# A change to a kernel

A Trainium2 kernel in Tile. Each change is traced through the code before it is run; then its result is given, and at the end why.

## The inputs

From the reference program:

~~~python
kernel_name = 'mk_seq_preln_d1_jaxref_r4_3aadac'
_drawn_inputs = setup_inputs
def setup_inputs(seed: int=0):
    np.random.seed(seed)
    _w = jnp.asarray
    def _L0_attn_setup():
        import jax, jax.numpy as jnp
        import numpy as np
        B, S, D = (4, 256, 512)
        H, G = (16, 2)
        HD = D // H
        def rotate_half(x):
            x1, x2 = (x[..., :x.shape[-1] // 2], x[..., x.shape[-1] // 2:])
            return jnp.concatenate([-x2, x1], axis=-1)
        key = jax.random.key(seed)
        ks = jax.random.split(key, 9)
        scale = 0.02
        return {'x': jax.random.normal(ks[0], (B, S, D), jnp.float32), 'wq': jax.random.normal(ks[1], (D, D), jnp.float32) * scale, 'bq': jnp.zeros((D,), jnp.float32), 'wk': jax.random.normal(ks[2], (D, G * HD), jnp.float32) * scale, 'bk': jnp.zeros((G * HD,), jnp.float32), 'wv': jax.random.normal(ks[3], (D, G * HD), jnp.float32) * scale, 'bv': jnp.zeros((G * HD,), jnp.float32), 'wo': jax.random.normal(ks[4], (D, D), jnp.float32) * scale, 'bo': jnp.zeros((D,), jnp.float32)}
    _L0_attn_in = _L0_attn_setup()
    def _L0_ffn_setup():
        import jax, jax.numpy as jnp
        import numpy as np
        E4M3_MAX = 448.0
        def _quant_e4m3(t):
            amax = jnp.max(jnp.abs(t)).astype(jnp.float32)
            scale = jnp.maximum(amax / E4M3_MAX, 1e-12)
            fp8 = (t.astype(jnp.float32) / scale).astype(jnp.float8_e4m3fn)
            return (fp8, scale)
        def _scaled_mm(a_fp8, b_fp8, sa, sb):
            acc = jnp.matmul(a_fp8.astype(jnp.float32), b_fp8.astype(jnp.float32))
            return (acc * (sa * sb)).astype(jnp.bfloat16)
        key = jax.random.key(seed)
        k1, k2 = jax.random.split(key)
        x = jax.random.normal(k1, (4, 512, 512), dtype=jnp.bfloat16)
        weight = (jax.random.normal(k2, (512, 512), dtype=jnp.bfloat16) * 0.02).astype(jnp.bfloat16)
        return {'x': x, 'weight': weight}
    _L0_ffn_in = _L0_ffn_setup()
    _d = {'L0_attn_x': _L0_attn_in['x'], 'L0_attn_wq': _L0_attn_in['wq'], 'L0_attn_bq': _L0_attn_in['bq'], 'L0_attn_wk': _L0_attn_in['wk'], 'L0_attn_bk': _L0_attn_in['bk'], 'L0_attn_wv': _L0_attn_in['wv'], 'L0_attn_bv': _L0_attn_in['bv'], 'L0_attn_wo': _L0_attn_in['wo'], 'L0_attn_bo': _L0_attn_in['bo'], 'L0_ffn_weight': _L0_ffn_in['weight']}
    _x0 = _d['L0_attn_x']
    _d['L0_attn_x'] = jax.random.normal(jax.random.fold_in(jax.random.key(seed), 1), (2, 2048, 512), dtype=_x0.dtype)
    del _x0
    return _d
def setup_inputs(seed=0):
    import zlib
    import numpy as np
    out = dict(_drawn_inputs(seed))
    spreads = {'L0_attn_bq': (0.0, 0.8),
     'L0_attn_bk': (0.0, 0.8),
     'L0_attn_bv': (0.0, 0.1),
     'L0_attn_bo': (0.0, 0.1)}
    factors = {'L0_attn_wq': 8.0, 'L0_attn_wk': 8.0, 'L0_attn_wv': 8.0}
    for name, (base, spread) in spreads.items():
        noise = np.random.default_rng([zlib.crc32(name.encode()), seed]).standard_normal(out[name].shape)
        drawn = base * np.exp(spread * noise) if base else spread * noise
        out[name] = jnp.asarray(drawn.astype(out[name].dtype))
    for name, factor in factors.items():
        out[name] = (out[name] * factor).astype(out[name].dtype)
    return out
~~~

## The kernel

This version passes the check below.

~~~python
from contextlib import ExitStack
import concourse.bass as bass
import concourse.tile as tile
from concourse import bass_isa, mybir
from concourse._compat import with_exitstack
from concourse.masks import make_identity
F32 = mybir.dt.float32
F32R = mybir.dt.float32r
BF16 = mybir.dt.bfloat16
U32 = mybir.dt.uint32
AF = mybir.ActivationFunctionType
ALU = mybir.AluOpType
AX = mybir.AxisListType
P = 128
HEADS = 16
GROUPS = 2
HD = 32
TB = 512
NT = TB // P
EPS = 1e-5
E4M3_MAX = 448.0
@with_exitstack
def preln_attn_fp8_ffn_kernel(
    ctx: ExitStack,
    tc: tile.TileContext,
    x: bass.AP,
    wq: bass.AP,
    bq: bass.AP,
    wk: bass.AP,
    bk: bass.AP,
    wv: bass.AP,
    bv: bass.AP,
    wo: bass.AP,
    bo: bass.AP,
    w_ffn: bass.AP,
    cos_t: bass.AP,
    sin_t: bass.AP,
    rot_t: bass.AP,
    out: bass.AP,
):
    nc = tc.nc
    B, S, D = x.shape
    NB = S // TB
    NTS = S // P
    NKB = S // TB
    DC = D // P
    NBLK = B * NB
    QUADS = HEADS // 4
    KD = GROUPS * HD
    SCALE = 1.0 / HD
    HB = 256
    HT = HB // P
    HALVES = TB // HB
    ROUND = 4
    ROUNDS = NTS // ROUND
    LEAD = 4
    ON_PE, ON_DVE, OTHER = "PE", "DVE", "other"
    LATER = "later"
    BACK = HB
    const = ctx.enter_context(tc.tile_pool(name="const", bufs=1))
    xpool = ctx.enter_context(tc.tile_pool(name="x", bufs=3))
    keys = ctx.enter_context(tc.tile_pool(name="keys", bufs=1))
    wide = ctx.enter_context(tc.tile_pool(name="wide", bufs=1))
    ppool = ctx.enter_context(tc.tile_pool(name="p", bufs=4))
    papool = ctx.enter_context(tc.tile_pool(name="pa", bufs=4))
    w2 = ctx.enter_context(tc.tile_pool(name="w2", bufs=6))
    cs = ctx.enter_context(tc.tile_pool(name="cs", bufs=1))
    small = ctx.enter_context(tc.tile_pool(name="small", bufs=4))
    dram = ctx.enter_context(tc.tile_pool(name="dram", bufs=1, space=bass.MemoryType.DRAM))
    ps_t = ctx.enter_context(tc.tile_pool(name="ps_t", bufs=1, space=bass.MemoryType.PSUM))
    ps_s = ctx.enter_context(tc.tile_pool(name="ps_s", bufs=1, space=bass.MemoryType.PSUM))
    ps_av = ctx.enter_context(tc.tile_pool(name="ps_av", bufs=1, space=bass.MemoryType.PSUM))
    def t2(name, dtype=F32):
        return w2.tile([P, TB], dtype, tag="w2", name=name)
    spread = [0]
    S_BANKS = 3
    s_next = [0]
    lent = [S_BANKS - 1]
    def s_bank():
        if s_next[0] == lent[0]:
            s_next[0] = (s_next[0] + 1) % S_BANKS
        tag = f"s{s_next[0]}"
        s_next[0] = (s_next[0] + 1) % S_BANKS
        return tag
    def bank(name, dtype=F32):
        shape = [P, TB * 4 // mybir.dt.size(dtype)] if dtype != F32 else [P, TB]
        if attending[0]:
            if lent[0] is None:
                lent[0] = s_next[0]
            return ps_s.tile(shape, dtype, tag=f"s{lent[0]}", name=name)
        if name[:2] in ("pk", "pq"):
            pool, tag = (ps_av, "av") if name[1] == "k" else (ps_s, f"s{S_BANKS - 1}")
            return pool.tile(shape, dtype, tag=tag, name=name)
        spread[0] += 1
        return ps_t.tile(shape, dtype, tag="EO"[spread[0] % 2], name=name)
    def give_back():
        if attending[0] and lent[0] is not None:
            s_next[0] = (lent[0] + 1) % S_BANKS
            lent[0] = None
    x_in = x.rearrange("b (n t p) d -> (b n) p t d", t=NT, p=P)
    y_out = out.rearrange("b (n t p) d -> (b n) p t d", t=NT, p=P)
    def load_x(n, name):
        t = xpool.tile([P, NT, D], F32, tag="x", name=f"x_{name}_{n}")
        nc.sync.dma_start(t, x_in[n])
        return t
    x_kv = {0: load_x(0, "kv")}
    wkv_sb = const.tile([P, DC, 2 * KD], F32, tag="wkv", name="wkv_sb")
    nc.scalar.dma_start(wkv_sb[:, :, :KD], wk.rearrange("(c p) n -> p c n", p=P))
    nc.scalar.dma_start(wkv_sb[:, :, KD:], wv.rearrange("(c p) n -> p c n", p=P))
    bkv_sb = const.tile([2 * KD, 1], F32, tag="bkv", name="bkv_sb")
    bq_sb = const.tile([P, DC], F32, tag="bq", name="bq_sb")
    with nc.allow_non_contiguous_dma(reason="biases onto partitions"):
        nc.scalar.dma_start(bkv_sb[:KD], bk.rearrange("(p o) -> p o", o=1))
        nc.scalar.dma_start(bkv_sb[KD:], bv.rearrange("(p o) -> p o", o=1))
    rot_sb = const.tile([P, P], F32, tag="rot", name="rot_sb")
    nc.scalar.dma_start(rot_sb, rot_t)
    attending = [False]
    def load_tables(n):
        blk = n % NB
        if attending[0] or n == 0:
            csb = cs.tile([P, 2, TB], F32, tag="cs", name=f"cs_{n}")
        else:
            csb = papool.tile([P, 2, TB], F32, tag="pa", name=f"cs_{n}")
        nc.sync.dma_start(csb[:, 0, :], cos_t[:, blk * TB : (blk + 1) * TB])
        nc.sync.dma_start(csb[:, 1, :], sin_t[:, blk * TB : (blk + 1) * TB])
        return csb
    tables = {0: load_tables(0)}
    x_kv[1] = load_x(1, "kv")
    wq_sb = const.tile([P, DC, D], F32, tag="wq", name="wq_sb")
    nc.scalar.dma_start(wq_sb, wq.rearrange("(c p) n -> p c n", p=P))
    with nc.allow_non_contiguous_dma(reason="biases onto partitions"):
        nc.scalar.dma_start(bq_sb, bq.rearrange("(c p) -> p c", p=P))
    tables[1] = load_tables(1)
    x_kv[2] = load_x(2, "kv")
    wo_sb = const.tile([P, DC, D], F32, tag="wo", name="wo_sb")
    ident = const.tile([P, P], F32, tag="ident", name="ident")
    make_identity(nc, ident)
    ident_bf = const.tile([P, P], BF16, tag="ident_bf", name="ident_bf")
    nc.vector.tensor_copy(ident_bf, ident)
    neg_half = const.tile([P, NT], F32, tag="neg_half", name="neg_half")
    nc.gpsimd.memset(neg_half, -0.5)
    ones = const.tile([P, HD], F32, tag="ones", name="ones")
    nc.gpsimd.memset(ones, 1.0)
    sel = const.tile([P, 4, P], F32R, tag="sel", name="sel")
    nc.gpsimd.memset(sel.bitcast(F32), 0.0)
    for j in range(4):
        nc.gpsimd.memset(sel[j * HD : j * HD + 2, j, :].bitcast(F32), -1.0)
    mrow = const.tile([P, HB], F32R, tag="mrow", name="mrow")
    nc.gpsimd.memset(mrow.bitcast(F32), 0.0)
    def layernorm_stats(src, mean, rstd, name, tiles=range(NT)):
        stats = small.tile([P, NT, 6], F32, tag="stats", name=f"stats_{name}")
        mv = small.tile([P, NT, 2], F32, tag="mv", name=f"mv_{name}")
        for i in tiles:
            yield ON_DVE
            nc.vector.bn_stats(stats[:, i, :], src[:, i, :])
            nc.vector.bn_aggr(mv[:, i, :], stats[:, i, :])
        at = slice(tiles[0], tiles[-1] + 1)
        var = small.tile([P, NT], F32, tag="var", name=f"var_{name}")
        engine = nc.gpsimd if attending[0] else nc.vector
        engine.tensor_scalar(var[:, at], mv[:, at, 1], EPS, None, ALU.add)
        engine.tensor_copy(mean[:, at], mv[:, at, 0])
        nc.gpsimd.tensor_tensor(rstd[:, at], var[:, at], neg_half[:, at], ALU.pow)
        if attending[0]:
            yield LATER
            yield OTHER
            yield LATER
    def quantized_scale(amax, scale, inv, name):
        across = bank(f"across_{name}")
        nc.tensor.transpose(across[:1, :P], amax, ident)
        whole = small.tile([1, 1], F32, tag="whole", name=f"whole_{name}")
        nc.vector.tensor_reduce(whole, across[:1, :P], AX.X, ALU.max)
        give_back()
        down = bank(f"down_{name}")
        nc.tensor.matmul(down[:, :1], sel[:1, 0, :].bitcast(F32), whole, start=True, stop=True)
        nc.vector.tensor_scalar(scale, down[:, :1], -1.0 / E4M3_MAX, 1e-12, ALU.mult, ALU.max)
        give_back()
        nc.vector.reciprocal(inv, scale)
    def round_e4m3(dst, v, magic):
        nc.vector.tensor_scalar(
            magic.bitcast(U32), v.bitcast(U32), 0x7F800000, None, ALU.bitwise_and
        )
        nc.vector.tensor_scalar(magic, magic, 2.0**-6, 1.5 * 2.0**20, ALU.max, ALU.mult)
        yield ON_DVE
        nc.vector.tensor_tensor(v, v, magic, ALU.add)
        nc.vector.tensor_tensor(dst, v, magic, ALU.subtract)
    def halves(src, rows, name):
        hi = t2(f"hi_{name}", F32R)
        lo = t2(f"lo_{name}", F32R)
        nc.scalar.copy(hi[:rows], src)
        nc.gpsimd.tensor_tensor(lo[:rows], src, hi[:rows].bitcast(F32), ALU.subtract)
        return hi, lo
    mean1 = const.tile([P, NBLK, NT], F32, tag="mean1", name="mean1")
    rstd1 = const.tile([P, NBLK, NT], F32, tag="rstd1", name="rstd1")
    def normalized(n, xt, xnT, name):
        def normalize(i):
            if attending[0]:
                xn = t2(f"xn_{name}_{i}")
                nc.scalar.activation(
                    xn, xt[:, i, :], AF.Identity, bias=neg_mean[:, i : i + 1]
                )
                nc.scalar.activation(xn, xn, AF.Copy, scale=rstd1[:, n, i : i + 1])
                return xn
            else:
                xn = ppool.tile([P, 2, TB], F32, tag="p", name=f"xn_{name}_{i}")[:, 0, :]
            nc.vector.tensor_scalar(
                xn,
                xt[:, i, :],
                mean1[:, n, i : i + 1],
                rstd1[:, n, i : i + 1],
                ALU.subtract,
                ALU.mult,
            )
            return xn
        if attending[0]:
            neg_mean = small.tile([P, NT], F32, tag="neg_mean", name=f"neg_mean_{name}")
            nc.scalar.mul(neg_mean, mean1[:, n, :], -1.0)
        for i in range(0, NT, 2):
            xn = {}
            for h in (i, i + 1):
                yield OTHER if attending[0] else ON_DVE
                xn[h] = normalize(h)
            for h in (i, i + 1):
                yield ON_PE
                tp = bank(f"tp_{name}_{h}")
                for c in range(DC):
                    nc.tensor.transpose(
                        tp[:, c * P : (c + 1) * P], xn[h][:, c * P : (c + 1) * P], ident
                    )
                nc.scalar.copy(
                    xnT[:, :, h * P : (h + 1) * P], tp.rearrange("p (c t) -> p c t", c=DC)
                )
                give_back()
    def product(dst, lhs, rhs, chunks=DC):
        for c in range(chunks):
            yield ON_PE
            nc.tensor.matmul(dst, lhs(c), rhs(c), start=(c == 0), stop=(c == chunks - 1))
    sign = const.tile([P, 1], F32, tag="sign", name="sign")
    nc.vector.tensor_reduce(sign, rot_sb, AX.X, ALU.add)
    nc.vector.tensor_scalar(sign, sign, -1.0, None, ALU.mult)
    def swapped(q, rows, name):
        t = t2(f"sw_{name}")
        half = HD // 2
        for at in range(0, rows, half):
            to = at ^ half
            nc.sync.dma_start(t[to : to + half, :], q[at : at + half, :])
        return t
    def rotate(t, csb, rows):
        nc.vector.scalar_tensor_tensor(
            t[:rows], t[:rows], sign[:rows], csb[:rows, 1, :], ALU.mult, ALU.mult
        )
    def rotated(q, csb, name):
        yield ON_PE
        r = bank(f"r_{name}")
        nc.tensor.matmul(r, rot_sb, q, start=True, stop=True)
        yield ON_DVE
        u = t2(f"u_{name}")
        nc.vector.tensor_tensor(u, r, csb[:, 1, :], ALU.mult)
        return u
    def rope(dst, q, u, rows, csb):
        nc.gpsimd.tensor_tensor(q[:rows], q[:rows], csb[:rows, 0, :], ALU.mult)
        nc.gpsimd.tensor_tensor(dst, u[:rows], q[:rows], ALU.add)
    stacked = {
        what: keys.tile([P, GROUPS, S], F32R, tag=what, name=what) for what in ("kS", "dkS")
    }
    halves_far = {
        (what, b): dram.tile([KD, 2, S], F32, tag=f"{what}_far_{b}", name=f"{what}_far_{b}")
        for what in ("kS", "dkS")
        for b in range(B)
    }
    vX = {}
    kx = const.tile([KD, BACK + TB], F32, tag="kx", name="kx")
    def stack(dst, src):
        for r, part in enumerate(src):
            nc.sync.dma_start(dst(slice(r * HD, (r + 1) * HD)).bitcast(F32), part)
    def fetch_keys(what, b, g):
        far = halves_far[what, b]
        stack(
            lambda rows: stacked[what][rows, g, :],
            [far[g * HD : (g + 1) * HD, h, :] for h in (0, 0, 1, 1)],
        )
    xnT_far = {
        n: dram.tile([P, DC, TB], F32, tag=f"xnT_far_{n}", name=f"xnT_far_{n}")
        for n in range(1, NBLK)
    }
    def load_xnT(n):
        t = xpool.tile([P, DC, TB], F32, tag="x", name=f"xnT_q_{n}")
        nc.sync.dma_start(t, xnT_far[n])
        return t
    def project_kv(n, xt, xnT, csb):
        b, blk = divmod(n, NB)
        yield from layernorm_stats(xt, mean1[:, n, :], rstd1[:, n, :], f"1_{n}")
        yield from normalized(n, xt, xnT, f"kv_{n}")
        if n > 0:
            nc.sync.dma_start(xnT_far[n], xnT)
        if b not in vX:
            vX[b] = wide.tile([P, NTS, GROUPS, HD], F32, tag="vX", name=f"vX_{b}", bufs=2)
        pk = bank(f"pk_{n}")
        yield from product(pk, lambda c: wkv_sb[:, c, :], lambda c: xnT[:, c, :])
        if blk == 0:
            nc.gpsimd.memset(kx[:, :BACK], 0.0)
        else:
            nc.gpsimd.tensor_copy(kx[:, :BACK], kx[:, TB:])
        kv = t2(f"kv_{n}")
        nc.scalar.activation(kv, pk, AF.Identity, bias=bkv_sb)
        give_back()
        if attending[0]:
            u = swapped(kv, KD, f"k_{n}")
        else:
            u = yield from rotated(kv, csb, f"k_{n}")
        yield ON_PE
        tv = bank(f"tv_{n}")
        for i in range(NT):
            nc.tensor.transpose(tv[:, i * P : (i + 1) * P], kv[:, i * P : (i + 1) * P], ident)
        nc.scalar.copy(
            vX[b][:, blk * NT : (blk + 1) * NT, :, :].rearrange("p i g d -> p i (g d)"),
            tv.rearrange("p (i k) -> p i k", i=NT)[:, :, KD:],
        )
        give_back()
        if attending[0]:
            beside.insert(0, Job(stack_keys(n, kv, u, csb), due=step[0] + 2))
        else:
            yield from stack_keys(n, kv, u, csb)
    def stack_keys(n, kv, u, csb):
        b, blk = divmod(n, NB)
        if attending[0]:
            yield ON_DVE
            rotate(u, csb, KD)
        rope(kx[:, BACK:], kv, u, KD, csb)
        if attending[0]:
            table_users[0] -= 1
        cols = slice(blk * TB, (blk + 1) * TB)
        for what in ("kS", "dkS"):
            yield OTHER
            if what == "kS":
                src = kx[:, BACK:]
            else:
                src = t2(f"dk_{n}")[:KD]
                nc.gpsimd.tensor_tensor(src, kx[:, BACK:], kx[:, :TB], ALU.subtract)
            if attending[0]:
                yield LATER
                yield OTHER
            far = halves_far[what, b]
            for h, part in enumerate(halves(src, KD, f"{what}_{n}")):
                nc.sync.dma_start(far[:, h, cols], part[:KD].bitcast(F32))
            if b == 0:
                far = far.rearrange("(g d) h t -> d h g t", g=GROUPS)
                stack(
                    lambda rows: stacked[what][rows, :, cols],
                    [far[:, h, :, cols] for h in (0, 0, 1, 1)],
                )
        keys_done.add(n)
    keys_done = set()
    table_users = [0]
    q_raw = {}
    def project_q(n, xnT, csb):
        for m in range(QUADS):
            pq = bank(f"pq_{n}_{m}")
            yield from product(
                pq, lambda c, m=m: wq_sb[:, c, m * P : (m + 1) * P], lambda c: xnT[:, c, :]
            )
            raw = wide.tile([P, TB], F32, tag="q", name=f"q_{n}_{m}", bufs=QUADS + 1)
            nc.scalar.activation(raw, pq, AF.Identity, bias=bq_sb[:, m : m + 1])
            give_back()
            if attending[0]:
                u = swapped(raw, P, f"q_{n}_{m}")
                beside.insert(0, Job(turn(n, m, raw, u, csb), due=step[0] + 2))
            else:
                u = yield from rotated(raw, csb, f"q_{n}_{m}")
                rope(raw, raw, u, P, csb)
                q_raw[n, m] = raw
                table_users[0] -= attending[0]
    def turn(n, m, raw, u, csb):
        yield ON_DVE
        rotate(u, csb, P)
        rope(raw, raw, u, P, csb)
        table_users[0] -= 1
        q_raw[n, m] = raw
    quads = [(n, quad) for n in range(NBLK) for quad in range(QUADS)]
    units = [(k, half) for k in range(len(quads)) for half in range(HALVES)]
    qst = {}
    landing = []
    def stack_queries(k):
        n, quad = quads[k]
        hi, lo = halves(q_raw.pop((n, quad)), P, f"q_{n}_{quad}")
        qst[k] = wide.tile([P, 4, TB], F32R, tag="qst", name=f"qst_{k}", bufs=2)
        far = dram.tile([P, 2, TB], F32, tag=f"q_far_{k % 2}", name=f"q_far_{k}")
        for h, part in enumerate((hi, lo)):
            nc.sync.dma_start(far[:, h, :], part.bitcast(F32))
        far = far.rearrange("(j d) h t -> d h j t", j=4)
        read = lambda: stack(
            lambda rows: qst[k][rows, :, :], [far[:, h, :, :] for h in (0, 1, 0, 1)]
        )
        if attending[0]:
            landing.append(read)
        else:
            read()
    def batch(k):
        return quads[k][0] // NB
    def group(k):
        return quads[k][1] // (QUADS // GROUPS)
    split = []
    def split_maxima():
        if split:
            mview, mx = split.pop()
            nc.gpsimd.tensor_tensor(
                mview[:, :, :, 1], mx, mview[:, :, :, 0].bitcast(F32), ALU.subtract
            )
    def scores_for_maxima():
        for u, (k, half) in enumerate(units):
            part = small.tile([P, HT, 4, NKB], F32, tag="part", name=f"part_{u}", bufs=3)
            order = [(i, kb) for i in range(HT) for kb in range(NKB)]
            for i, kb in order if u else sorted(order, key=lambda at: at[1]):
                for j in range(4):
                    s = ps_s.tile([P, TB], F32, tag=s_bank(), name=f"s_{u}_{i}_{kb}_{j}")
                    at = (half * HT + i) * P
                    nc.tensor.matmul(
                        s,
                        qst[k][:, j, at : at + P],
                        stacked["kS"][:, group(k), kb * TB : (kb + 1) * TB],
                        start=True,
                        stop=True,
                    )
                    nc.vector.tensor_reduce(part[:, i, j, kb : kb + 1], s, AX.X, ALU.max)
                    if j == 1:
                        yield u
                if (i, kb) == (HT - 1, NKB - 1):
                    mview = mrow.rearrange("p (i j r) -> p i j r", i=HT, j=4)
                    mx = small.tile([P, HT, 4], F32, tag="mx", name=f"mx_{u}")
                    nc.vector.tensor_reduce(mx, part, AX.X, ALU.max)
                    nc.scalar.copy(mview[:, :, :, 0], mx)
                    split.append((mview, mx))
                yield u
    maxima = {}
    def gather_maxima(u, tp):
        split_maxima()
        for i in range(HT):
            nc.tensor.transpose(
                tp[:, i * P : (i + 1) * P], mrow[:, i * P : (i + 1) * P].bitcast(F32), ident
            )
        mT = wide.tile([P, HB], F32R, tag="mT", name=f"mT_{u}")
        nc.scalar.copy(mT, tp[:, :HB])
        maxima[u] = mT
    mean2 = const.tile([P, NBLK, NT], F32, tag="mean2", name="mean2")
    rstd2 = const.tile([P, NBLK, NT], F32, tag="rstd2", name="rstd2")
    amax2 = const.tile([P, NBLK * NT], F32, tag="amax2", name="amax2")
    y_far = [
        dram.tile([P, NT, D], F32, tag=f"y_far_{n}", name=f"y_far_{n}") for n in range(NBLK - 2)
    ]
    y_near = {}
    def add_bias(xt):
        rows = bo.partition_broadcast(P).unsqueeze(1).broadcast_to([P, NT, D])
        nc.gpsimd.dma_start(out=xt, in_=rows, accum_op=ALU.add)
    def add_output(n, xt, attn, i, dims=range(DC)):
        po = bank(f"po_{n}_{i}_{dims[0]}")
        yield from product(
            po,
            lambda c: attn[:, dims[c], i * P : (i + 1) * P],
            lambda c: wo_sb[:, dims[c], :],
            len(dims),
        )
        yield ON_DVE
        nc.vector.tensor_tensor(xt[:, i, :], po, xt[:, i, :], ALU.add)
        give_back()
    def second_norm(n, xt, tiles=range(NT)):
        yield from layernorm_stats(
            xt, mean2[:, n, :], rstd2[:, n, :], f"2_{n}_{tiles[0]}", tiles
        )
        ends = small.tile([P, NT, 2], F32, tag="ends", name=f"ends_{n}_{tiles[0]}")
        for i in tiles:
            for e, op in enumerate((ALU.max, ALU.min)):
                yield ON_DVE
                nc.vector.tensor_reduce(ends[:, i, e : e + 1], xt[:, i, :], AX.X, op)
        at = slice(tiles[0], tiles[-1] + 1)
        yield ON_DVE
        for e in range(2):
            end = ends[:, at, e]
            nc.gpsimd.tensor_tensor(end, end, mean2[:, n, at], ALU.subtract)
            nc.gpsimd.tensor_tensor(end, end, rstd2[:, n, at], ALU.mult)
        yield LATER
        yield ON_DVE
        nc.vector.tensor_reduce(
            amax2[:, n * NT + tiles[0] : n * NT + tiles[-1] + 1],
            ends[:, at, :],
            AX.X,
            ALU.max,
            apply_absolute_value=True,
        )
    def finish_block(n, attn):
        yield OTHER
        xt = x_res.pop(n)
        for i in range(NT):
            yield from add_output(n, xt, attn, i)
        if n < len(y_far):
            nc.sync.dma_start(y_far[n], xt)
        else:
            y_near[n] = xt
        beside.append(Job(ending(second_norm(n, xt), f"res_{n}")))
        if n == NBLK - 2:
            fetch_y(0, xpool, "x")
            fetch_y(1, wide, "xnT")
            fetch_y(3, wide, "attn", bufs=2)
    def finish_most(n, xt, attn):
        yield OTHER
        for i in range(NT):
            yield from add_output(n, xt, attn, i, range(DC - 1))
    def finish_rest(n, xt, attn, half):
        yield OTHER
        tiles = range(half * HT, (half + 1) * HT)
        for i in tiles:
            yield from add_output(n, xt, attn, i, range(DC - 1, DC))
        beside.append(Job(second_norm(n, xt, tiles)))
        y_near[n] = xt
    def fetch_y(n, pool, tag, **more):
        y_near[n] = pool.tile([P, NT, D], F32, tag=tag, name=f"y_{n}", **more)
        nc.sync.dma_start(y_near[n], y_far[n])
    def fetch_y_over_keys(n, what, g):
        y_near[n] = stacked[what][:, g, :].bitcast(F32).rearrange("p (i d) -> p i d", i=NT)
        nc.sync.dma_start(y_near[n], y_far[n])
    w_scale = const.tile([P, 1], F32, tag="w_scale", name="w_scale")
    wT = const.tile([P, DC, D], BF16, tag="wT", name="wT")
    def prepare_weight(w_all):
        w = [w_all[:, o, :] for o in range(DC)]
        wmax = small.tile([P, DC], F32, tag="wmax", name="wmax")
        for o in range(DC):
            yield ON_DVE
            nc.vector.tensor_reduce(
                wmax[:, o : o + 1], w[o], AX.X, ALU.max, apply_absolute_value=True
            )
        wmax1 = small.tile([P, 1], F32, tag="wmax1", name="wmax1")
        nc.vector.tensor_reduce(wmax1, wmax, AX.X, ALU.max)
        yield LATER
        yield ON_PE
        inv = const.tile([P, 1], F32, tag="winv", name="winv")
        quantized_scale(wmax1, w_scale, inv, "w")
        for o in range(DC):
            yield ON_DVE
            v = t2(f"w_scaled_{o}")
            nc.vector.tensor_scalar(v, w[o], inv, None, ALU.mult)
            magic = t2(f"w_magic_{o}")
            yield from round_e4m3(w[o], v, magic)
            yield ON_PE
            tp = bank(f"wtp_{o}", BF16)[:, :D].rearrange("p (c t) -> p c t", c=DC)
            for c in range(DC):
                nc.tensor.transpose(tp[:, c, :], w[o][:, c * P : (c + 1) * P], ident_bf)
            nc.scalar.copy(wT[:, :, o * P : (o + 1) * P], tp)
            give_back()
    def run(steps):
        for _ in steps:
            pass
    def wide_block(tag, name, bufs=1):
        return wide.tile([P, DC, TB], F32, tag=tag, name=name, bufs=bufs)
    def together(*runs):
        live = list(runs)
        while live:
            for steps, n in list(live):
                for _ in range(n):
                    if next(steps, "end") == "end":
                        live.remove((steps, n))
                        break
    def first(steps, n):
        for _ in range(n):
            if next(steps, "end") == "end":
                return
            yield
    FRONT = 1 + 3 * NT
    MIDDLE = DC + 1
    QUERIES = DC + 2
    scores = scores_for_maxima()
    PART = HT * 2
    with tc.manual_schedule():
        xnT = {
            0: wide_block("xnT", "xnT_kv_0"),
            1: wide_block("attn", "xnT_kv_1", 2),
            2: wide_block("attn", "xnT_kv_2", 2),
            3: wide_block("qst", "xnT_kv_3", 2),
        }
        kv = {n: project_kv(n, x_kv[n], xnT[n], tables[n]) for n in (0, 1)}
        q0 = project_q(0, xnT[0], tables[0])
        run(first(kv[0], FRONT))
        together((kv[0], 1), (first(kv[1], FRONT), 2))
        x_kv[3] = load_x(3, "kv")
        kv[2] = project_kv(2, x_kv[2], xnT[2], load_tables(2))
        queries = first(q0, 1 + QUERIES)
        together((kv[1], 1), (queries, 1), (first(kv[2], FRONT), 2))
        assert (0, 0) in q_raw
        stack_queries(0)
        nc.sync.dma_start(wo_sb, wo.rearrange("(c p) n -> p c n", p=P))
        queries = first(q0, QUERIES)
        together((kv[2], 1), (queries, 1))
        kv[3] = project_kv(3, x_kv[3], xnT[3], load_tables(3))
        together((first(kv[3], FRONT), 2), (first(scores, PART), 1))
        together((first(kv[3], MIDDLE), 1), (first(scores, PART), 1))
        together((kv[3], 1), (first(scores, PART), 1))
        run(first(scores, PART))
        gather_maxima(0, ps_s.tile([P, TB], F32, tag=s_bank(), name="mtp_0"))
    attending[0] = True
    class Job:
        def __init__(self, steps, kind=None, due=0, tables=False):
            self.steps = steps
            self.tables = tables
            self.due = due
            self.kind = kind
            if kind is None:
                self.step()
        def waits(self):
            return self.tables and table_users[0] > 0
        def step(self):
            if self.kind is not None:
                self.tables = False
            self.kind = next(self.steps, None)
            if self.kind == LATER:
                self.due = step[0] + 1
                self.kind = next(self.steps)
    step = [0]
    NEVER = 10**9
    queue = [Job(q0, ON_PE)]
    owner = [queue[0]]
    table_users[0] = QUADS - sum((0, m) in q_raw or m == 0 for m in range(QUADS))
    beside = []
    finishing = []
    attn_of = {}
    def fill(kind, pieces=1):
        for _ in range(pieces):
            ready = [job for job in queue if job.due <= step[0] and not job.waits()]
            if lent[0] is not None:
                ready = [job for job in ready if job is owner[0]]
            able = [
                (jobs, job)
                for jobs, some in ((finishing, finishing[:1]), (queue, ready), (beside, beside))
                for job in some
                if job.kind in (kind, OTHER) and job.due <= step[0]
            ]
            if able:
                do(*able[0])
    def do(jobs, job):
        held = lent[0]
        job.step()
        if held is None and lent[0] is not None:
            owner[0] = job
        if job.kind is None:
            jobs.remove(job)
    without_x = {}
    x_res = {}
    x_taken, x_done, x_asked = [], set(), set()
    def advance():
        ready = [job for job in queue if job.due < NEVER and not job.waits()]
        if lent[0] is not None:
            ready = [owner[0]]
        for jobs, some in ((queue, ready), (beside, list(beside))):
            for job in some[:1]:
                do(jobs, job)
    def take_x(name):
        while len(x_taken) >= 3 and x_taken[-3] not in x_done:
            advance()
        x_taken.append(name)
    def ending(steps, name):
        yield from steps
        x_done.add(name)
    def later(project, n, x, *makes):
        yield OTHER
        made = [make() for make in makes]
        table_users[0] = QUADS if project is project_q else 1
        csb = load_tables(n)
        yield from project(n, x, *made, csb)
    unbiased, biased = [], set()
    def stack_next(u):
        k, half = units[u]
        n, quad = quads[k]
        if half == 0:
            if k + 1 < len(quads) and k + 1 not in qst:
                while quads[k + 1] not in q_raw:
                    advance()
                stack_queries(k + 1)
        b = batch(k)
        if b + 1 < B and n == (b + 1) * NB - 1 and quad == 2 and half == 1:
            while (b + 2) * NB - 1 not in keys_done:
                advance()
            fetch_keys("kS", b + 1, 0)
            fetch_keys("dkS", b + 1, 0)
        if b > 0 and n == b * NB and quad == 0 and half == 0:
            fetch_keys("kS", b, 1)
            fetch_keys("dkS", b, 1)
    def ask(u):
        k, half = units[u]
        for m in unbiased:
            add_bias(x_res[m])
            biased.add(m)
            if m in without_x:
                without_x.pop(m).due = step[0] + 2
        unbiased.clear()
        n, quad = quads[k]
        if half == 0 and quad == 0:
            if NB + n < NBLK:
                m = NB + n
                take_x(f"kv_{m}")
                make = lambda m=m: wide_block("xnT", f"xnT_kv_{m}")
                steps = later(project_kv, m, load_x(m, "kv"), make)
                queue.append(Job(ending(steps, f"kv_{m}"), due=step[0] + 2, tables=True))
            if n + 1 < NBLK:
                take_x(f"q_{n + 1}")
                steps = later(project_q, n + 1, load_xnT(n + 1))
                queue.append(Job(ending(steps, f"q_{n + 1}"), due=step[0] + 2, tables=True))
            if n == NBLK - 2:
                take_x("w")
                w_all = xpool.tile([P, DC, D], BF16, tag="x", name="w_ffn")
                nc.sync.dma_start(w_all, w_ffn.rearrange("(c p) k -> p c k", p=P))
                queue.append(Job(ending(prepare_weight(w_all), "w"), due=step[0] + 2))
        soon = len(queue) <= 2 and u % (QUADS * HALVES) > 0 or n == NBLK - 1
        free = len(x_taken) < 3 or x_taken[-3] in x_done
        if n > 0 and n - 1 not in x_asked and soon and (free or len(queue) <= 1):
            x_asked.add(n - 1)
            take_x(f"res_{n - 1}")
            x_res[n - 1] = load_x(n - 1, "res")
            unbiased.append(n - 1)
            if n == NBLK - 1:
                take_x(f"res_{n}")
                x_res[n] = load_x(n, "res")
                unbiased.append(n)
        if n == NBLK - 1 and quad == 3 and half == 0:
            fetch_y_over_keys(4, "kS", 0)
            fetch_y_over_keys(5, "dkS", 0)
    def finish_heads(u, both, sums):
        k, half = units[u]
        n, quad = quads[k]
        nc.scalar.copy(both[:, 1, :], sums)
        for c in range(HB // P):
            yield ON_DVE
            piece = both[:, 1, c * P : (c + 1) * P]
            nc.vector.reciprocal(piece, piece)
        nc.gpsimd.tensor_tensor(
            attn_of[n][:, quad, half * HB : (half + 1) * HB], both[:, 0, :], both[:, 1, :], ALU.mult
        )
        if n == NBLK - 1:
            if quad == QUADS - 2 and half == HALVES - 1:
                queue.append(Job(finish_most(n, x_res[n], attn_of[n])))
            elif quad == QUADS - 1:
                queue.append(Job(finish_rest(n, x_res[n], attn_of[n], half)))
        elif quad == QUADS - 1 and half == HALVES - 1:
            job = Job(finish_block(n, attn_of.pop(n)))
            if n not in biased:
                job.due = NEVER
                without_x[n] = job
            queue.append(job)
    def columns(u, chunks, probs, av):
        k, half = units[u]
        for kc, p in zip(chunks, probs):
            if kc == NTS - 2 and u + 1 < len(units):
                tp = ps_t.tile([P, 4 * HB], F32, tag="E", name=f"mtp_{u + 1}")
                gather_maxima(u + 1, tp)
            for j in range(4):
                nc.tensor.matmul(
                    av[j * HD : (j + 1) * HD, :],
                    vX[batch(k)][:, kc, group(k), :],
                    p[:, j, :],
                    start=(kc == 0),
                    stop=(kc == NTS - 1),
                    tile_position=(0, j * HD),
                    skip_group_check=True,
                )
    def sum_up(dst, parts, start, stop):
        for i, part in enumerate(parts):
            for j in range(4):
                nc.tensor.matmul(
                    dst[j * HD : (j + 1) * HD, :],
                    ones,
                    part[:, j, :],
                    start=start and i == 0,
                    stop=stop and i == len(parts) - 1,
                    tile_position=(0, j * HD),
                    skip_group_check=True,
                )
    def add_pair(u, kc, a, b):
        far = kc % ROUND == 2
        pa = papool.tile(
            [P, 4, HB],
            F32,
            tag="pa" if far else "pair",
            name=f"pa_{u}_{kc}",
            bufs=4 if far else 2,
        )
        nc.gpsimd.tensor_tensor(pa, a, b, ALU.add)
        return pa
    def probabilities(u, T, kc):
        k, half = units[u]
        if kc < 2:
            for j in range(4):
                nc.tensor.matmul(
                    T[:, j, :],
                    sel[:, j, :],
                    maxima[u],
                    start=(j % 2 == 0),
                    stop=True,
                    skip_group_check=True,
                )
        for j in range(0, 4, 2):
            nc.tensor.matmul(
                T[:, j : j + 2, :],
                stacked["dkS"][:, group(k), kc * P : (kc + 1) * P],
                qst[k][:, j : j + 2, half * HB : (half + 1) * HB],
                start=False,
                stop=True,
                skip_group_check=True,
            )
        p = ppool.tile([P, 4, HB], F32, tag="p", name=f"p_{u}_{kc}")
        nc.scalar.activation(p, T, AF.Exp, scale=SCALE)
        return p
    with tc.manual_schedule():
        for _ in range(LEAD):
            next(scores)
        for u, (k, half) in enumerate(units):
            n, quad = quads[k]
            if half == 0 and quad == 0:
                attn_of[n] = wide.tile(
                    [P, QUADS, TB], F32, tag="attn", name=f"attn_{n}", bufs=2
                )
            stack_next(u)
            banks = [
                ps_t.tile([P, 4, HB], F32, tag="EO"[parity], name=f"T_{u}_{parity}")
                for parity in range(2)
            ]
            far_sums = []
            whole = u == len(units) - 1
            ending_soon = u >= len(units) - 2
            pieces = 2 if ending_soon else 1
            for r in range(ROUNDS):
                chunks = list(range(r * ROUND, (r + 1) * ROUND))
                step[0] += 1
                while r == 1 and landing:
                    landing.pop()()
                if r == 2:
                    ask(u)
                last = r == ROUNDS - 1
                next(scores, None)
                probs = [probabilities(u, banks[kc % 2], kc) for kc in chunks[:2]]
                pair = add_pair(u, chunks[0], *probs)
                next(scores, None)
                if r > 0:
                    fill(ON_PE, pieces)
                probs.append(probabilities(u, banks[0], chunks[2]))
                next(scores, None)
                probs.append(probabilities(u, banks[1], chunks[3]))
                if ending_soon:
                    fill(ON_DVE)
                if not (last and whole):
                    far_sums.append(add_pair(u, chunks[2], *probs[2:]))
                    nc.gpsimd.dma_start(out=far_sums[r], in_=pair, accum_op=ALU.add)
                if r == 2:
                    nc.gpsimd.dma_start(out=far_sums[1], in_=far_sums[0], accum_op=ALU.add)
                fill(ON_PE, pieces)
                next(scores, None)
                split_maxima()
                fill(ON_DVE, 3 if finishing else 2)
                if r == 0:
                    avs = ps_av.tile([P, 2, HB], F32, tag="av", name=f"avs_{u}")
                columns(u, chunks, probs, avs[:, 0, :])
                if u > 0 and r == 0:
                    sum_up(avs[:, 1, :], far_before[1:3], False, False)
                elif u > 0 and r == 1:
                    sum_up(avs[:, 1, :], far_before[3:], False, True)
                    finishing.append(Job(finish_heads(u - 1, both, avs[:, 1, :])))
            both = w2.tile([P, 2, HB], F32, tag="both", name=f"both_{u}", bufs=1)
            nc.scalar.copy(both[:, 0, :], avs[:, 0, :])
            far_before = far_sums
        sums = ps_s.tile([P, TB], F32, tag=s_bank(), name="sums_last")[:, :HB]
        sum_up(sums, [pair, *probs[2:], *far_sums[1:]], True, True)
        finishing.append(Job(finish_heads(u, both, sums)))
        fetch_y_over_keys(2, "kS", 1)
        attending[0] = False
        for jobs in (finishing, queue, beside):
            while jobs:
                jobs[0].step()
                if jobs[0].kind is None:
                    jobs.pop(0)
    xmax = small.tile([P, 1], F32, tag="xmax", name="xmax")
    nc.vector.tensor_reduce(xmax, amax2, AX.X, ALU.max)
    x_scale = small.tile([P, 1], F32, tag="x_scale", name="x_scale")
    x_inv = small.tile([P, 1], F32, tag="x_inv", name="x_inv")
    quantized_scale(xmax, x_scale, x_inv, "x")
    times = const.tile([P, NBLK, NT], F32, tag="times", name="times")
    nc.vector.tensor_scalar(times, rstd2, x_inv, None, ALU.mult)
    plus = const.tile([P, NBLK, NT], F32, tag="plus", name="plus")
    nc.vector.scalar_tensor_tensor(plus, mean2, -1.0, times, ALU.mult, ALU.mult)
    y_scale = small.tile([P, 1], F32, tag="y_scale", name="y_scale")
    nc.vector.tensor_tensor(y_scale, x_scale, w_scale, ALU.mult)
    rounded = {}
    def round_half(n, half):
        v = ppool.tile([P, 2, D], F32, tag="p", name=f"v8_{n}_{half}")
        magic = wide.tile([P, 2, D], F32, tag="qst", name=f"magic_{n}_{half}", bufs=2)
        xq = papool.tile([P, 2, D], BF16, tag="pa", name=f"xq_{n}_{half}")
        for h in range(2):
            i = 2 * half + h
            nc.scalar.activation(
                v[:, h, :],
                y_near[n][:, i, :],
                AF.Identity,
                bias=plus[:, n, i : i + 1],
                scale=times[:, n, i : i + 1],
            )
        run(round_e4m3(xq, v, magic))
        rounded[n, half] = v, xq
    def transposed(n, i):
        xq = rounded[n, i // 2][1]
        tp = ps_s.tile([P, DC, P], BF16, tag=f"s{i % 2}", name=f"xtp_{n}_{i}")
        for c in range(DC):
            nc.tensor.transpose(tp[:, c, :], xq[:, i % 2, c * P : (c + 1) * P], ident_bf)
        xqT = w2.tile([P, DC, P], BF16, tag="w2", name=f"xqT_{n}_{i}")
        nc.scalar.copy(xqT, tp)
        return xqT
    def multiplied(n, i, xqT):
        v = rounded[n, i // 2][0]
        py = ps_t.tile([P, D], F32, tag="EO"[i % 2], name=f"py_{n}_{i}")
        for c in range(DC):
            nc.tensor.matmul(py, xqT[:, c, :], wT[:, c, :], start=(c == 0), stop=(c == DC - 1))
        y = w2.tile([P, D], BF16, tag="w2", name=f"y_{n}_{i}")
        nc.scalar.activation(y, py, AF.Copy, scale=y_scale)
        nc.vector.tensor_tensor(v[:, i % 2, :], y_near[n][:, i, :], y, ALU.add)
        if i % 2:
            nc.sync.dma_start(y_out[n][:, i - 1 : i + 1, :], v)
    with tc.manual_schedule():
        tiles = [(n, i) for n in range(NBLK) for i in range(NT)]
        AHEAD = 4
        for n, i in tiles[:AHEAD:2]:
            round_half(n, i // 2)
        ready = transposed(0, 0)
        for at, (n, i) in enumerate(tiles):
            if i % 2 == 0 and at + AHEAD < len(tiles):
                m, j = tiles[at + AHEAD]
                round_half(m, j // 2)
            ahead = transposed(*tiles[at + 1]) if at + 1 < len(tiles) else None
            multiplied(n, i, ready)
            ready = ahead
_INS = [
    "L0_attn_x",
    "L0_attn_wq",
    "L0_attn_bq",
    "L0_attn_wk",
    "L0_attn_bk",
    "L0_attn_wv",
    "L0_attn_bv",
    "L0_attn_wo",
    "L0_attn_bo",
    "L0_ffn_weight",
]
_OUTS = [((2, 2048, 512), "float32")]
def _tables(seq):
    import numpy as np
    exponent = np.arange(0, HD, 2, dtype=np.float32) / np.float32(HD)
    inv_freq = np.float32(1.0) / np.power(np.float64(2500), exponent).astype(np.float32)
    freqs = np.outer(inv_freq, np.arange(seq, dtype=np.float32)).astype(np.float32)
    freqs = np.tile(freqs, (P // (HD // 2), 1))
    rot = np.zeros((P, P), np.float32)
    for m in range(P):
        lower = m % HD < HD // 2
        rot[m + HD // 2 if lower else m - HD // 2, m] = -1.0 if lower else 1.0
    return {"cos": np.cos(freqs), "sin": np.sin(freqs), "rot": rot}
def kernel(**inputs):
    import numpy as _np
    import concourse.bacc as _bacc
    import concourse.tile as _tile
    from concourse import mybir as _mybir
    from concourse.bass_utils import run_bass_kernel_spmd as _run
    nc = _bacc.Bacc("TRN2", target_bir_lowering=False, num_devices=1)
    arrays, args = {}, []
    given = {name: inputs[name] for name in _INS}
    given.update(_tables(inputs["L0_attn_x"].shape[1]))
    for name, a in given.items():
        a = _np.ascontiguousarray(a)
        arrays[f"in_{name}_dram"] = a
        args.append(nc.dram_tensor(f"in_{name}_dram", a.shape, _mybir.dt.from_np(a.dtype), kind="ExternalInput").ap())
    for i, (shape, dtype) in enumerate(_OUTS):
        dt = _mybir.dt.from_np(_np.dtype(dtype))
        args.append(nc.dram_tensor(f"out_{i}_dram", shape, dt, kind="ExternalOutput").ap())
    with _tile.TileContext(nc) as tc:
        preln_attn_fp8_ffn_kernel(tc, *args)
    r = _run(nc, [arrays], core_ids=[0])
    return r.results[0]["out_0_dram"]
~~~

## The check

Each version is built for the chip and then run in the instruction-level simulator with its race detector on. The run must end, and the outputs must be finite and agree with the reference within bounds. A version can fail by a data race, a semaphore race, a deadlock, NaN or inf, wrong values, a read of memory that it has not written, or a refusal by the build. The simulator fills memory that was never written with NaN and refuses most reads of bytes that still belong to an earlier tile. Tile gives a tile its slot at its first write; tiles of one tag take their slots in the order in which the code first writes them, while other ready work may be reordered; a deadlock over slots is found when the kernel is built.

## Change 1, to the kernel above

~~~diff
--- before.py
+++ after.py
@@ -719,16 +719,16 @@
         if n == NBLK - 1 and quad == 3 and half == 0:
             fetch_y_over_keys(4, "kS", 0)
             fetch_y_over_keys(5, "dkS", 0)
-    def finish_heads(u, both, sums):
+    def finish_heads(u, av, sums):
         k, half = units[u]
         n, quad = quads[k]
-        nc.scalar.copy(both[:, 1, :], sums)
         for c in range(HB // P):
             yield ON_DVE
-            piece = both[:, 1, c * P : (c + 1) * P]
+            piece = sums[:, c * P : (c + 1) * P]
             nc.vector.reciprocal(piece, piece)
-        nc.gpsimd.tensor_tensor(
-            attn_of[n][:, quad, half * HB : (half + 1) * HB], both[:, 0, :], both[:, 1, :], ALU.mult
+        yield ON_DVE
+        nc.vector.tensor_tensor(
+            attn_of[n][:, quad, half * HB : (half + 1) * HB], av, sums, ALU.mult
         )
         if n == NBLK - 1:
             if quad == QUADS - 2 and half == HALVES - 1:
@@ -757,6 +757,8 @@
                     tile_position=(0, j * HD),
                     skip_group_check=True,
                 )
+    def in_one(u):
+        return 0 <= u < len(units) - 3
     def sum_up(dst, parts, start, stop):
         for i, part in enumerate(parts):
             for j in range(4):
@@ -833,6 +835,9 @@
                 next(scores, None)
                 probs = [probabilities(u, banks[kc % 2], kc) for kc in chunks[:2]]
                 pair = add_pair(u, chunks[0], *probs)
+                if last and not whole or r < 2 and in_one(u - 1):
+                    far, at = (far_sums, 1) if last else (far_before, r + 2)
+                    nc.gpsimd.dma_start(out=far[at], in_=far[at - 1], accum_op=ALU.add)
                 next(scores, None)
                 if r > 0:
                     fill(ON_PE, pieces)
@@ -844,26 +849,26 @@
                 if not (last and whole):
                     far_sums.append(add_pair(u, chunks[2], *probs[2:]))
                     nc.gpsimd.dma_start(out=far_sums[r], in_=pair, accum_op=ALU.add)
-                if r == 2:
+                if r == 2 and whole:
                     nc.gpsimd.dma_start(out=far_sums[1], in_=far_sums[0], accum_op=ALU.add)
                 fill(ON_PE, pieces)
                 next(scores, None)
                 split_maxima()
-                fill(ON_DVE, 3 if finishing else 2)
+                fill(ON_DVE, 4 if finishing else 2)
                 if r == 0:
                     avs = ps_av.tile([P, 2, HB], F32, tag="av", name=f"avs_{u}")
                 columns(u, chunks, probs, avs[:, 0, :])
-                if u > 0 and r == 0:
+                if u > 0 and r == 0 and not in_one(u - 1):
                     sum_up(avs[:, 1, :], far_before[1:3], False, False)
-                elif u > 0 and r == 1:
+                elif u > 0 and r == (2 if in_one(u - 1) else 1):
                     sum_up(avs[:, 1, :], far_before[3:], False, True)
-                    finishing.append(Job(finish_heads(u - 1, both, avs[:, 1, :])))
-            both = w2.tile([P, 2, HB], F32, tag="both", name=f"both_{u}", bufs=1)
-            nc.scalar.copy(both[:, 0, :], avs[:, 0, :])
+                    finishing.append(Job(finish_heads(u - 1, av, avs[:, 1, :])))
+            av = w2.tile([P, HB], F32, tag="av", name=f"av_{u}", bufs=1)
+            nc.scalar.copy(av, avs[:, 0, :])
             far_before = far_sums
         sums = ps_s.tile([P, TB], F32, tag=s_bank(), name="sums_last")[:, :HB]
         sum_up(sums, [pair, *probs[2:], *far_sums[1:]], True, True)
-        finishing.append(Job(finish_heads(u, both, sums)))
+        finishing.append(Job(finish_heads(u, av, sums)))
         fetch_y_over_keys(2, "kS", 1)
         attending[0] = False
         for jobs in (finishing, queue, beside):
~~~

### Trace

1. Hunks in order.
 - `finish_heads` takes `av` instead of `both`. The ACT copy of the sums is dropped, `reciprocal` works in place on `sums` (PSUM), a `yield ON_DVE` is added, and the multiply moves from GpSimd to VectorE.
 - `in_one(u)` is new: true for 0 <= u < 61, since NBLK = 8 and `len(units)` = 8·4·2 = 64.
 - A chained accumulate DMA is issued early in a round on tag `pa`: `far[at]` += `far[at - 1]`.
 - The old `r == 2` DMA stays only for `whole`.
 - `fill(ON_DVE, 4 ...)` replaces 3.
 - `sum_up` at r 0 is skipped when `in_one(u - 1)`, and the second `sum_up` moves to r 2 in that case.
 - `both` [P,2,HB] becomes `av` [P,HB], tag `av` in `w2`, bufs 1.
 - The closing `finish_heads` call passes `av`.

2. Is the condition parsed as intended? `last and not whole or r < 2 and in_one(u - 1)` groups as two conjunctions. For u = 0, `in_one(-1)` is false, so `far_before` is never read while undefined; at r 3 the pair is `(far_sums, 1)`, and `far_sums` then holds entries 0, 1, 2. For u = 1, r 0 gives at = 2 and r 1 gives at = 3, both on `far_before`, which has four entries. The names `far` and `at` are plain locals of the outer body; the inner functions that use those names assign them or take them as parameters.

3. Does every partial sum reach the denominator once? Middle unit 10: each `far_sums[r]` holds chunks 2 and 3 of its round plus the pair through the existing DMA. At r 3, far[1] += far[0]. In unit 11, r 0, far[2] += far[1]; at r 1, far[3] += far[2]; at r 2, `sum_up(... far_before[3:] ...)` multiplies one tile holding all 16 chunks. Nothing is counted twice, because the r 0 `sum_up` is skipped by `not in_one(u - 1)`.

4. The tail. Units 61 and 62 have `in_one` false. Each still gets far[1] += far[0] at its r 3, then r 0 of the next unit sums [1:3] and r 1 sums [3:]. Unit 63 is `whole`: the r 2 DMA folds far[0] into far[1] after far[2] is appended, and `[pair, *probs[2:], *far_sums[1:]]` adds the rest. Totals agree.

5. Are the accumulate DMAs ordered? The Trainium skill's DMA page says an accumulate reads its destination and writes it later, with nothing holding the bytes, so an earlier DMA's semaphore must be awaited. far[3] receives the pair DMA at unit 10 r 3 and far[2] at unit 11 r 1. Both name the same tile, and Tile tracks RAW and WAW between tile accesses and emits the waits, DMAs included. No hand semaphore appears in the code.

6. Slots of `pa`, bufs 4. At unit 11 r 0 the new tile needs far_before[0]; its last reader is the DMA of unit 10 r 3, already issued. At r 1 it needs far_before[1], last read by the r 0 DMA at the top of that round. At r 2, far_before[2], last read by the r 1 DMA. At r 3, far_before[3], last read by the r 2 `sum_up`. Each reader precedes the reuse in code, so three old or new tiles plus the new one make exactly four. For the false case the readers sit at r 0 and r 1, earlier still. The Pool queue may stall on a DMA, but those DMAs depend on nothing later on Pool.

7. Accumulation bits in the `avs` bank. `columns` with kc = 0 uses start on each of the four 32-partition quadrants, clearing the bank's bits there. Columns 256..511 stay clear until r 2, when `sum_up` runs with `start=False`. A matmul without `first_mm` overwrites where the bit is clear, so the first and only part overwrites. Later kc values carry no start, so the sums are not disturbed. The one-part case needs no second add.

8. Legality of the new operands. `reciprocal` reads and writes fp32 PSUM on VectorE, which the skill's PSUM page allows. `tensor_tensor` has `av` in SBUF and `sums` in PSUM: one PSUM tensor input, the limit stated there. The output `attn` is fp32 SBUF. The multiply could not have stayed on GpSimd with a PSUM input, and it has moved to `nc.vector`.

9. Same bank, two engines: PE accumulates avs[:,0,:] while DVE rewrites avs[:,1,:]. That would collide if unordered, but Tile serializes any same-bank pair of two engines within a tensor, and both halves belong to the one tile `avs_u`. VectorE writes do not alter the bits, so kc 12..15 keep accumulating.

10. Is `av_{u-1}` (bufs 1) read before `av_u` is written? The `Job` constructor runs to the first yield. Three more steps remain: reciprocal 0, reciprocal 1, multiply. For `in_one(u - 1)` the job is appended at the end of r 2; the r 3 `fill(ON_DVE, 4 ...)` serves `finishing` first, and three of its four pieces end the job. `due` is 0, and the `lent` filter touches only `ready`. The `av` copy follows the r loop. For u - 1 = 61 or 62 the append is at r 1 and r 2 finishes it. The generator holds the old `av` object as an argument.

11. Reuse of `avs` (bufs 1): `avs_{u+1}` is first written at r 0 by `columns`, after the r 3 reciprocals and multiply and the ACT copy of unit u. No reader remains.

12. Downstream timing. `finish_block` joins the queue at r 3 instead of r 2. `ask` runs at r 2 before the old append as well, so it sees the same queue there; `without_x` is filled before the next unit's `ask`. attn_7 is first written at unit 57 r 3 (by `finish_heads(56)`). `fetch_y(3, wide, "attn")` comes only after finish_block(6), whose four tiles of five steps take several more rounds and whose `due` waits on the next `ask`, so first-write order stands. finish_most and finish_rest come from units 61 to 63, which keep the old rounds.

13. End: `sums` now stays in its `s` bank through the reciprocals, drained first by `for jobs in (finishing, queue, beside)`. Later users of s0 and s1 are in `transposed`, after that drain. `av_63` was copied after unit 63's rounds, before the final job.

14. Weighing: no fault was found. The riskiest access is the single-slot `av` together with the in-place PSUM reciprocal, closed by `fill(ON_DVE, 4 if finishing else 2)` at r 3. The longer DMA chain closes through Tile's tracking and the one-step-ahead release of each `pa` slot. The forecast is a pass.

Verdict before the run: it passes the check (chance of passing: 90 in 100).

### Result

The version passed the check. It also gave the right result on a Trainium2 chip.

## Why change 1 passed

A near version deadlocked:

~~~text
DeadlockException: Deadlock detected!
Tile attn_3_8122 (needed by I-8686, InstTensorTensor from kernel.py::730) is waiting for a slot of tag 'attn' of pool 'wide' (bufs=2); all of that tag's slots are held by attn_1_3178, attn_2_5640.
If the tiles on a line above must be live at the same time, raise bufs= for their tag or give some of them another tag.
  line 978, in kernel: with _tile.TileContext(nc) as tc:
~~~

From that version to this one:

~~~diff
--- before.py
+++ after.py
@@ -855,5 +855,5 @@
                 next(scores, None)
                 split_maxima()
-                fill(ON_DVE, 3 if finishing else 2)
+                fill(ON_DVE, 4 if finishing else 2)
                 if r == 0:
                     avs = ps_av.tile([P, 2, HB], F32, tag="av", name=f"avs_{u}")
~~~

The change could most easily have broken in the pace of `fill`. `finish_heads` gains a `yield ON_DVE`, so after the `Job` constructor it needs three steps instead of two. For units under `in_one`, all three fall in round 3, where `finishing` is served before `queue` and `beside`.

Pieces that the round's last `fill(ON_DVE, ...)` call offers to other jobs per unit, in a middle unit with no `ending_soon` (the `fill(ON_PE, pieces)` calls are the same in all three):
- before the change: 2 + 2 + (3 − 2) + 2 = 7;
- near version, `fill(ON_DVE, 3 if finishing else 2)`: 2 + 2 + 2 + 0 = 6;
- this version, with 4: 2 + 2 + 2 + 1 = 7.

The fourth piece keeps the old rate. In the near version the message shows `attn_3` waiting at an `InstTensorTensor`, likely the multiply in `finish_heads`, while `attn_1` and `attn_2` hold both slots. `attn_1` is last read by `add_output` inside `finish_block`, so likely that block's queued work had not been issued when `finish_heads(24)`, at unit 25 round 3, first wrote `attn_3`. The exact backlog was not run.

The rule comes from the message and the code: tag `attn` has two slots, so the readers of `attn_1` must be issued before the first write of `attn_3`.

The trace in hindsight. The count that decides is only half made: step 10 finds three remaining steps and four pieces, and uses them to show that `av` is read in time. Three pieces would do that too, since the job ends in round 3 either way. What the fourth piece protects is the rate of the other jobs, seven `ON_DVE` pieces a unit against six, and no step counts it. Step 12 looks at the `attn` slots only near `attn_7` and `fetch_y(3, wide, "attn")`, while the near version stopped at `attn_3`; its words "it sees the same queue there" are asserted, not counted. The result settles the doubts on single-slot `av`, the longer accumulate chain and the in-place PSUM reciprocal, on the chip as well.

To carry over. When a job that is served first gains a yield, recount the pieces per unit left for the queued jobs, and check that they still issue the last readers of a two-slot tile before the code first writes the tile two later.
